# A change to a kernel

A Trainium2 kernel in Tile for eight cores. Each change is traced through the code before it is run; then its result is given, and at the end why.

## The inputs

From the reference program:

~~~python
kernel_name = 'mk_decoder_preln_d1_seqx_r8_f1216f'
~~~

The reference program's inputs, by name, type and shape, before any split over the cores:

~~~text
x: bfloat16 [8, 128, 128]
ctx_768: bfloat16 [8, 77, 96]
L0_attn_wq: bfloat16 [128, 1024]
L0_attn_wk_down: bfloat16 [128, 64]
L0_attn_wv_down: bfloat16 [128, 64]
L0_attn_wk_up: bfloat16 [32, 128]
L0_attn_wv_up: bfloat16 [32, 128]
L0_attn_wo: bfloat16 [1024, 128]
L0_xattn_Wq: bfloat16 [128, 1024]
L0_xattn_Wk: bfloat16 [96, 1024]
L0_xattn_Wv: bfloat16 [96, 1024]
L0_xattn_Wo: bfloat16 [1024, 128]
L0_xattn_bo: bfloat16 [128]
L0_ffn_up: bfloat16 [8, 256, 128]
L0_ffn_gate: bfloat16 [8, 256, 128]
L0_ffn_down: bfloat16 [8, 128, 256]
L0_ffn_router: bfloat16 [8, 128]
L0_ffn_w_up_s: bfloat16 [256, 128]
L0_ffn_w_gate_s: bfloat16 [256, 128]
L0_ffn_w_down_s: bfloat16 [128, 256]
~~~

## The kernel

This version passes the check below.

~~~python
from contextlib import ExitStack
from concourse import mybir
import concourse.bass as bass
SHARD = ("core_a", "core_b", "hbm")
F32, BF, F16 = mybir.dt.float32, mybir.dt.bfloat16, mybir.dt.float16
AF, ALU, AX = mybir.ActivationFunctionType, mybir.AluOpType, mybir.AxisListType
NEG = -1.0e30
def input_shard_spec():
    return {"x": (SHARD, None, None), "ctx_768": (SHARD, None, None)}
def kernel(tc, ins, outs):
    nc = tc.nc
    E = mybir.EngineType
    with tc.sbuf_pool(name="sb", bufs=1) as sb, tc.psum_pool(name="ps", bufs=1) as ps:
        with tc.manual_schedule(engines={E.PE, E.Activation, E.DVE, E.Pool, E.SP}):
            with ExitStack() as stack:
                _body(tc, nc, ins, outs[0], sb, ps, stack)
def _body(tc, nc, ins, out, sb, ps, stack):
    V, S, P, mm, tr = nc.vector, nc.scalar, nc.gpsimd, nc.tensor.matmul, nc.tensor.transpose
    def T(name, shape, dt):
        return sb.tile(shape, dt, name=name)
    cnt = [0]
    def bank(tag, dt=F32, pool=None):
        cnt[0] += 1
        n = 512 if dt == F32 else 1024
        return (pool or ps).tile([128, n], dt, name="ps%d" % cnt[0], tag="c", bufs=4)
    def warm(n, cols=512):
        pw = bank("c")
        for _ in range(n):
            mm(pw[:, :cols], onesb[:], onesb[:].unsqueeze(1).to_broadcast([128, cols // 128, 128]), start=True, stop=True)
    x_sb = T("x_sb", [128, 128], BF)
    wqT = T("wqT", [128, 8, 128], BF)
    ku = T("ku", [32, 128], BF)
    vu = T("vu", [32, 128], BF)
    kuT = T("kuT", [128, 32], BF)
    vuT = T("vuT", [128, 32], BF)
    WqT = T("WqT", [128, 8, 128], BF)
    upT = T("upT", [128, 1, 2048], BF)
    gtT = T("gtT", [128, 1, 2048], BF)
    dnT = T("dnT", [128, 2, 1024], BF)
    usT = T("usT", [128, 1, 256], BF)
    gsT = T("gsT", [128, 1, 256], BF)
    dsT = T("dsT", [128, 2, 128], BF)
    wkd = T("wkd", [128, 64], BF)
    wvd = T("wvd", [128, 64], BF)
    wo = T("wo", [128, 8, 128], BF)
    ctx = T("ctx", [77, 96], BF)
    Wk = T("Wk", [96, 1024], BF)
    Wv = T("Wv", [96, 1024], BF)
    Wo = T("Wo", [128, 8, 128], BF)
    bo = T("bo", [1, 128], BF)
    rt = T("rt", [8, 128], BF)
    ld = nc.sync.dma_start
    ldt = nc.sync.dma_start_transpose
    S.preload_act_table_set("natural_log_exp_and_others")
    ld(out=x_sb[:], in_=ins["x"][0, :, :])
    ldt(out=wqT[:], in_=ins["L0_attn_wq"][:, :])
    S.dma_start(out=ku[:], in_=ins["L0_attn_wk_up"][:, :])
    S.dma_start(out=wkd[:], in_=ins["L0_attn_wk_down"][:, :])
    S.dma_start(out=wvd[:], in_=ins["L0_attn_wv_down"][:, :])
    ld(out=ctx[:], in_=ins["ctx_768"][0, :, :])
    ld(out=Wk[:], in_=ins["L0_xattn_Wk"][:, :])
    ld(out=vu[:], in_=ins["L0_attn_wv_up"][:, :])
    ld(out=Wv[:], in_=ins["L0_xattn_Wv"][:, :])
    ldt(out=WqT[:], in_=ins["L0_xattn_Wq"][:, :])
    ld(out=wo[:], in_=ins["L0_attn_wo"][:, :].rearrange("(h d) c -> d h c", h=8))
    ld(out=Wo[:], in_=ins["L0_xattn_Wo"][:, :].rearrange("(h d) c -> d h c", h=8))
    ld(out=rt[:], in_=ins["L0_ffn_router"][:, :])
    ld(out=bo[:], in_=ins["L0_xattn_bo"][:].unsqueeze(0))
    ldt(out=gsT[:], in_=ins["L0_ffn_w_gate_s"][:, :])
    ldt(out=usT[:], in_=ins["L0_ffn_w_up_s"][:, :])
    ldt(out=gtT[:], in_=ins["L0_ffn_gate"][:, :, :].rearrange("e h c -> (e h) c"))
    ldt(out=upT[:], in_=ins["L0_ffn_up"][:, :, :].rearrange("e h c -> (e h) c"))
    ldt(out=dsT[:], in_=ins["L0_ffn_w_down_s"][:, :])
    ldt(out=dnT[:], in_=ins["L0_ffn_down"][:, :, :].rearrange("e c h -> (e c) h"))
    idf = T("idf", [128, 128], F32)
    idb = T("idb", [128, 128], BF)
    idh = T("idh", [128, 128], F16)
    mk = T("mk", [128, 4, 128], BF)
    onesf = T("onesf", [128, 128], F32)
    onesb = T("onesb", [128, 128], BF)
    eps = T("eps", [128, 1], F32)
    nhalf = T("nhalf", [128, 1], F32)
    iota8 = T("iota8", [128, 8], mybir.dt.uint32)
    idn = T("idn", [128, 128], BF)
    nmx = T("nmx", [128, 2, 4, 32], BF)
    V.memset(onesf[:], 1.0)
    V.memset(onesb[:], 1.0)
    V.memset(mk[:], 0.0)
    V.memset(eps[:], 1e-5)
    V.memset(nhalf[:], -0.5)
    V.memset(nmx[:], 0.0)
    P.affine_select(out=idf[:], in_=onesf[:], pattern=[[-1, 128]], compare_op=ALU.is_equal, fill=0.0, base=0, channel_multiplier=1)
    V.tensor_copy(idb[:], idf[:])
    V.tensor_copy(idh[:], idf[:])
    P.affine_select(out=mk[:, 0:2, :], in_=mk[:, 0:2, :], pattern=[[0, 2], [-1, 128]], compare_op=ALU.is_ge, fill=NEG, base=0, channel_multiplier=1)
    P.affine_select(out=mk[:, 2:4, :], in_=mk[:, 2:4, :], pattern=[[0, 2], [1, 128]], compare_op=ALU.is_ge, fill=NEG, base=0, channel_multiplier=-1)
    wkr = T("wkr", [128, 2, 4, 32], F32)
    wvf = T("wvf", [128, 64], F32)
    P.tensor_copy(wkr[:], wkd[:].rearrange("p (g l) -> p g l", g=2).unsqueeze(2).to_broadcast([128, 2, 4, 32]))
    P.tensor_copy(wvf[:], wvd[:])
    P.iota(iota8[:], pattern=[[1, 8]], base=0, channel_multiplier=0)
    P.tensor_scalar(idn[:], idf[:], NEG, 1.0, op0=ALU.mult, op1=ALU.mult)
    def stats(src, tag):
        st = T("st" + tag, [128, 6], F32)
        mv = T("mv" + tag, [128, 2], F32)
        V.bn_stats(st[:], src)
        V.bn_aggr(mv[:], st[:])
        return mv
    def rstd_act(mv, tag):
        l = T("lr" + tag, [128, 1], F32)
        r = T("r" + tag, [128, 1], F32)
        S.activation(l[:], mv[:, 1:2], AF.Ln, bias=eps[:, 0:1])
        S.activation(r[:], l[:], AF.Exp, scale=-0.5)
        return r
    cT = T("cT", [96, 77], BF)
    Khi = T("Khi", [128, 8, 77], F16)
    Klo = T("Klo", [128, 8, 77], F16)
    Vhi = T("Vhi", [128, 8, 77], F16)
    Vlo = T("Vlo", [128, 8, 77], F16)
    G = T("G", [128, 16, 77], F16)
    U = T("U", [77, 16, 128], F16)
    Wvo = T("Wvo", [128, 2, 128], F32)
    Wvc = T("Wvc", [128, 2, 128], F32)
    wsum = T("wsum", [128, 2], F32)
    rtT = T("rtT", [128, 8], F32)
    def copy(eng, o, i):
        (S.copy if eng is S else eng.tensor_copy)(o, i)
    evac = {}
    def f_cT(eng):
        pc = bank("c", BF)
        tr(pc[:96, :77], ctx[:], idb[:77, :77])
        copy(eng, cT[:], pc[:96, :77])
    rtm = T("rtm", [8, 1], F32)
    def f_rt():
        m = rtm
        rc = T("rtc", [8, 128], F32)
        P.tensor_scalar(m[:], m[:], 1.0 / 128, 1.0, op0=ALU.mult, op1=ALU.mult)
        P.tensor_scalar(rc[:], rt[:], m[:, 0:1], None, op0=ALU.subtract)
        return rc
    def f_rt2(rc):
        pc = bank("c")
        tr(pc[:, :8], rc[:], idf[:8, :8])
        evac["rt"] = lambda: S.copy(rtT[:], pc[:, :8])
    def f_KV(W_, hi, lo, half, eng=None, ceng=None):
        pk = bank("c")
        for i in range(4):
            c = half * 4 + i
            mm(pk[:, i * 77:i * 77 + 77], W_[:, c * 128:c * 128 + 128], cT[:], start=True, stop=True)
        sl = slice(half * 4, half * 4 + 4)
        v = pk[:, :308].rearrange("p (c j) -> p c j", c=4)
        cnt[0] += 1
        f = T("kv%d" % cnt[0], [128, 4, 77], F32)
        if eng is not P:
            S.copy(hi[:, sl, :], v)
        if eng is V:
            V.tensor_sub(lo[:, sl, :], v, hi[:, sl, :])
            return
        copy(ceng or S, f[:], v)
        if eng is P:
            P.tensor_copy(hi[:, sl, :], f[:])
        P.tensor_sub(lo[:, sl, :], f[:], hi[:, sl, :])
    def hd(b, i):
        return (b // 2) * 8 + 2 * i + (b % 2)
    def f_G(b, eng, pg, part=(0, 1, 2, 3)):
        for i in part:
            h = hd(b, i)
            s = slice(64 * (h % 2), 64 * (h % 2) + 64)
            o = pg[:, i * 77:i * 77 + 77]
            mm(o, WqT[s, h // 2, :], Khi[s, h // 2, :], start=True, stop=False)
            mm(o, WqT[s, h // 2, :], Klo[s, h // 2, :], start=False, stop=True)
        v = pg[:, :308].rearrange("p (c j) -> p c j", c=4)
        def ev(eng):
            if eng is S:
                S.mul(G[:, b * 4:b * 4 + 4, :], v, 0.125)
            else:
                V.tensor_scalar(G[:, b * 4:b * 4 + 4, :], v, 0.125, None, op0=ALU.mult)
        evac["G%d" % b] = ev
        if eng:
            ev(eng)
    def f_U(b, eng, pu, part=(0, 1, 2, 3)):
        for i in part:
            h = hd(b, i)
            s = slice(64 * (h % 2), 64 * (h % 2) + 64)
            o = pu[:77, i * 128:i * 128 + 128]
            mm(o, Vhi[s, h // 2, :], Wo[s, h // 2, :], start=True, stop=False)
            mm(o, Vlo[s, h // 2, :], Wo[s, h // 2, :], start=False, stop=True)
        def ev(eng):
            copy(eng, U[:, b * 4:b * 4 + 4, :], pu[:77, :].rearrange("p (c j) -> p c j", c=4))
        evac["U%d" % b] = ev
        if eng:
            ev(eng)
    def f_W():
        pW = bank("c")
        for h in range(8):
            mm(pW[32 * (h % 4):32 * (h % 4) + 32, (h // 4) * 128:(h // 4) * 128 + 128], vuT[:], wo[:, h, :], start=True, stop=True)
        V.tensor_copy(Wvo[:], pW[:, :256])
        V.tensor_reduce(wsum[:], Wvo[:], axis=AX.X, op=ALU.add)
        P.tensor_scalar(wsum[:], wsum[:], 1.0 / 128, 1.0, op0=ALU.mult, op1=ALU.mult)
        P.tensor_sub(Wvc[:], Wvo[:], wsum[:].unsqueeze(2).to_broadcast([128, 2, 128]))
    with tc.psum_pool(name="psA", bufs=1) as psA:
        pS = psA.tile([128, 4, 4, 128], F32, name="pS")
        warm(2)
        pku = bank("c", BF)
        def mask(h):
            mm(pS[:, h, :, :], idb[:], mk[:], start=True, stop=False, skip_group_check=True)
        mask(0)
        mask(1)
        mask(2)
        tr(pku[:, :32], ku[:], idb[:32, :32])
        warm(1)
        mv1 = stats(x_sb[:], "1")
        r1 = rstd_act(mv1, "1")
        ln1 = T("ln1", [128, 128], F32)
        V.tensor_scalar(ln1[:], x_sb[:], mv1[:, 0:1], r1[:, 0:1], op0=ALU.subtract, op1=ALU.mult)
        V.tensor_copy(kuT[:], pku[:, :32])
        pT = bank("c")
        tr(pT[:, :128], ln1[:], idf[:])
        lnT = T("lnT", [128, 128], F32)
        V.tensor_copy(lnT[:], pT[:, :128])
        pA = bank("c")
        for h in range(8):
            mm(pA[:, h * 32:h * 32 + 32], wqT[:, h, :], kuT[:], start=True, stop=True)
        A = T("A", [128, 256], F32)
        S.mul(A[:], pA[:, :256], 128.0 ** -0.5)
        mask(3)
        pk = bank("c")
        for g in range(2):
            mm(pk[:, g * 128:g * 128 + 128], wkr[:, g, :, :], lnT[:], start=True, stop=True)
        kT = T("kT", [128, 2, 128], F32)
        V.tensor_copy(kT[:], pk[:, 0:256])
        pq = bank("c")
        for g in range(2):
            mm(pq[:, g * 128:g * 128 + 128], A[:, g * 128:g * 128 + 128], lnT[:], start=True, stop=True)
        qT = T("qT", [128, 2, 128], F32)
        S.copy(qT[:], pq[:, 0:256])
        f_cT(V)
        pv = bank("c")
        mm(pv[:, :64], lnT[:], wvf[:], start=True, stop=True)
        vl = T("vl", [128, 64], F32)
        V.tensor_copy(vl[:], pv[:, :64])
        pvu = bank("c", BF)
        tr(pvu[:, :32], vu[:], idb[:32, :32])
        V.tensor_copy(vuT[:], pvu[:, :32])
        xc1 = T("xc1", [128, 128], F32)
        V.tensor_scalar(xc1[:], x_sb[:], mv1[:, 0:1], None, op0=ALU.subtract)
        for g in range(2):
            for h in range(4):
                s = slice(32 * h, 32 * h + 32)
                mm(pS[:, h, g, :], qT[s, g, :], kT[s, g, :], start=False, stop=True, skip_group_check=True)
        V.tensor_reduce(nmx[:, :, :, 0].rearrange("p g h -> p h g"), pS[:, :, 0:2, :], axis=AX.X, op=ALU.max, negate=True)
        f_KV(Wk, Khi, Klo, 0, S)
        f_KV(Wk, Khi, Klo, 1, V)
        f_KV(Wv, Vhi, Vlo, 0, P)
        pn = bank("c", BF)
        for g in range(2):
            tr(pn[:, g * 128:g * 128 + 128], nmx[:, g, :, :], idb[:])
        f_W()
        nmT = T("nmT", [128, 2, 128], BF)
        S.copy(nmT[:], pn[:, :256])
        for g in range(2):
            for h in range(4):
                s = slice(32 * h, 32 * h + 32)
                mm(pS[:, h, 2 + g, :], kT[s, g, :], qT[s, g, :], start=False, stop=True, skip_group_check=True)
        for g in range(2):
            for h in range(4):
                s = slice(32 * h, 32 * h + 32)
                mm(pS[:, h, 2 + g, :], onesb[s, :], nmT[s, g, :], start=False, stop=True, skip_group_check=True)
        PT = [T("PT%d" % g, [128, 4, 128], F32) for g in range(2)]
        for g in range(2):
            S.activation(PT[g][:], pS[:, :, 2 + g, :], AF.Exp)
        f_G(0, V, bank("c"))
        f_G(1, V, bank("c"))
        pT2 = bank("c")
        mm(pT2[:, :128], xc1[:], idf[:], start=True, stop=False)
        pden = [bank("c"), None]
    psB = stack.enter_context(tc.psum_pool(name="psB", bufs=1))
    def big(i):
        cnt[0] += 1
        return psB.tile([128, 512], F32, name="pb%d" % cnt[0], tag="B%d" % i, bufs=1)
    lden = T("lden", [128, 256], F32)
    rd = T("rd", [128, 256], F32)
    yT = T("yT", [128, 256], F32)
    pden[1] = big(0)
    py = [big(2), big(1)]
    def den(g):
        for h in range(4):
            mm(pden[g][32 * h:32 * h + 32, 0:128], onesf[:, 0:32], PT[g][:, h, :], start=True, stop=True)
    def ydot(g):
        for h in range(4):
            mm(py[g][32 * h:32 * h + 32, 0:128], vl[:, 32 * g:32 * g + 32], PT[g][:, h, :], start=True, stop=True)
    den(0)
    den(1)
    ydot(0)
    ydot(1)
    cs = [slice(0, 128), slice(128, 256)]
    for g in range(2):
        S.activation(lden[:, cs[g]], pden[g][:, 0:128], AF.Ln)
    for g in range(2):
        S.activation(rd[:, cs[g]], lden[:, cs[g]], AF.Exp, scale=-1.0)
        V.tensor_mul(yT[:, cs[g]], py[g][:, 0:128], rd[:, cs[g]])
    px1 = big(3)
    mm(px1[:, :128], idb[:], x_sb[:], start=True, stop=False)
    f_KV(Wv, Vhi, Vlo, 1, P, V)
    for g in range(2):
        mm(pT2[:, :128], Wvc[:, g, :], yT[:, cs[g]], start=False, stop=(g == 1))
    for g in range(2):
        mm(px1[:, :128], yT[:, cs[g]], Wvo[:, g, :], start=False, stop=(g == 1))
    pg2, pg3 = big(0), big(1)
    for i in range(4):
        f_G(2, None, pg2, (i,))
        f_G(3, None, pg3, (i,))
    V.tensor_reduce(rtm[:], rt[:], axis=AX.X, op=ALU.add)
    xh = T("xh", [128, 128], F16)
    xl = T("xl", [128, 128], F16)
    S.copy(xh[:], pT2[:, :128])
    V.tensor_sub(xl[:], pT2[:, :128], xh[:])
    mv2 = stats(px1[:, :128], "2")
    x1 = T("x1", [128, 128], F32)
    ve2 = T("ve2", [128, 1], F32)
    r2 = T("r2", [128, 1], F32)
    P.tensor_scalar(ve2[:], mv2[:, 1:2], 1e-5, 1.0, op0=ALU.add, op1=ALU.mult)
    P.tensor_tensor(r2[:], ve2[:], nhalf[:], op=ALU.pow)
    rc = f_rt()
    evac["G2"](S)
    evac["G3"](V)
    S.copy(x1[:], px1[:, :128])
    if True:
        nm2 = [T("nm2%d" % b, [128, 4], BF) for b in range(4)]
        P2 = [T("P2%d" % b, [128, 4, 77], F32) for b in range(4)]
        Pn = [T("Pn%d" % b, [128, 4, 77], F16) for b in range(4)]
        PT2 = [T("PT2%d" % b, [77, 4, 128], F16) for b in range(4)]
        den2 = [T("den%d" % b, [128, 4], F32) for b in range(4)]
        rden = [T("rden%d" % b, [128, 4], F32) for b in range(4)]
        pB = [big(2), bank("c"), big(0), big(1)]
        pu0, pu1 = bank("c"), bank("c")
        v4 = lambda t: t.rearrange("p (c j) -> p c j", c=4)
        def smm(b, lo):
            mm(pB[b][:, :308], (xl if lo else xh)[:], G[:, b * 4:b * 4 + 4, :], start=(lo == 0), stop=(lo == 1), skip_group_check=True)
        def mx(b):
            V.tensor_reduce(nm2[b][:], v4(pB[b][:, :308]), axis=AX.X, op=ALU.max, negate=True)
            mm(pB[b][:, :308], idb[:], nm2[b][:].unsqueeze(2).to_broadcast([128, 4, 77]), start=False, stop=True, skip_group_check=True)
            S.activation(P2[b][:], v4(pB[b][:, :308]), AF.Exp, scale=r2[:, 0:1])
        def upair(b0, t0, t1, part):
            for i in part:
                f_U(b0, None, t0, (i,))
                f_U(b0 + 1, None, t1, (i,))
        for b in range(4):
            smm(b, 0)
            smm(b, 1)
        mx(0)
        mx(1)
        upair(0, pu0, pu1, (0, 1))
        mx(2)
        upair(0, pu0, pu1, (2, 3))
        mx(3)
        pu2, pu3 = bank("c"), big(3)
        upair(2, pu2, pu3, range(4))
        f_rt2(rc)
        def mul(b, eng):
            eng.tensor_mul(Pn[b][:], P2[b][:], rden[b][:].unsqueeze(2).to_broadcast([128, 4, 77]))
        pts = {}
        def trs(b, eng):
            pts[b] = bank("c", F16) if b == 1 else psB.tile([128, 1024], F16, name="pts%d" % b, tag="B%d" % (2, 3, 0, 1)[b], bufs=1)
            for i in range(4):
                tr(pts[b][:77, i * 128:i * 128 + 128], Pn[b][:, i, :], idh[:])
            copy(eng, PT2[b][:], pts[b][:77, :512].rearrange("p (c j) -> p c j", c=4))
        def accu(b):
            for i in range(4):
                mm(px2[:, :128], PT2[b][:, i, :], U[:, b * 4 + i, :], start=False, stop=(b == 3 and i == 3))
        def dsum(b):
            V.tensor_reduce(den2[b][:], P2[b][:], axis=AX.X, op=ALU.add)
        def rcp(b):
            V.reciprocal(rden[b][:], den2[b][:])
        evac["U0"](S)
        evac["U1"](S)
        evac["U2"](S)
        dsum(0)
        rcp(0)
        dsum(1)
        mul(0, P)
        dsum(2)
        rcp(1)
        mul(1, P)
        dsum(3)
        rcp(2)
        rcp(3)
        mul(2, V)
        mul(3, V)
        trs(0, S)
        trs(1, V)
        px2 = bank("c")
        mm(px2[:, :128], idf[:], x1[:], start=True, stop=False)
        mm(px2[:, :128], onesb[0:1, :], bo[:], start=False, stop=False)
        evac["U3"](S)
        evac["rt"]()
        trs(2, V)
        trs(3, V)
        accu(0)
        accu(1)
        accu(2)
        accu(3)
        pw = big(1)
        for _ in range(4):
            mm(pw[:], onesb[:], onesb[:].unsqueeze(1).to_broadcast([128, 4, 128]), start=True, stop=True)
        x2 = T("x2", [128, 128], F32)
        mv3 = stats(px2[:, :128], "3")
        S.copy(x2[:], px2[:, :128])
        r3 = rstd_act(mv3, "3")
        S.preload_act_table_set("silu_and_others")
        pr = bank("c")
        tr(pr[:, :128], x2[:], idf[:])
        x3T = T("x3T", [128, 128], F32)
        ln3 = T("ln3", [128, 128], BF)
        V.tensor_scalar(ln3[:], x2[:], mv3[:, 0:1], r3[:, 0:1], op0=ALU.subtract, op1=ALU.mult)
        V.tensor_copy(x3T[:], pr[:, :128])
        warm(2)
        pl3 = bank("c", BF)
        l3T = T("l3T", [128, 128], BF)
        tr(pl3[:, :128], ln3[:], idb[:])
        V.tensor_copy(l3T[:], pl3[:, :128])
        pl = bank("c")
        mm(pl[:, :8], x3T[:], rtT[:], start=True, stop=True)
        mx8 = T("mx8", [128, 8], F32)
        ix8 = T("ix8", [128, 8], mybir.dt.uint32)
        nmk = T("nmk", [128, 8], BF)
        V.max(mx8[:], pl[:, :8])
        V.max_index(ix8[:], mx8[:], pl[:, :8])
        V.tensor_tensor(nmk[:], iota8[:], ix8[:, 0:1].to_broadcast([128, 8]), op=ALU.not_equal)
        every = T("every", [64, 8, 256], BF)
        ob = T("ob", [128, 128], BF)
        with tc.collective(replica_groups=[list(range(8))], shared_outs=[every[:]], sems=2) as cc:
            recv = cc.sems
            h_sb = T("h_sb", [128, 18, 128], BF)
            s_sb = T("s_sb", [128, 18, 128], BF)
            pss = bank("c")
            for j in range(2):
                mm(pss[:, j * 128:j * 128 + 128], gsT[:, 0, j * 128:j * 128 + 128], l3T[:], start=True, stop=True)
            for j in range(2):
                mm(pss[:, 256 + j * 128:256 + j * 128 + 128], usT[:, 0, j * 128:j * 128 + 128], l3T[:], start=True, stop=True)
            S.activation(s_sb[:, 16:18, :], pss[:, :256], AF.Silu)
            V.tensor_mul(h_sb[:, 16:18, :], s_sb[:, 16:18, :], pss[:, 256:512])
            pG = [big(b) for b in range(4)]
            def gate(b):
                for i in range(4):
                    c = b * 4 + i
                    mm(pG[b][:, i * 128:i * 128 + 128], gtT[:, 0, c * 128:c * 128 + 128], l3T[:], start=(i == 0), stop=False, skip_group_check=True)
            def up(b):
                pu = bank("c")
                for i in range(4):
                    c = b * 4 + i
                    mm(pu[:, i * 128:i * 128 + 128], upT[:, 0, c * 128:c * 128 + 128], l3T[:], start=True, stop=True)
                return pu
            def inj(b):
                for k in range(2):
                    e = b * 2 + k
                    mm(pG[b][:, 256 * k:256 * k + 256], nmk[:, e:e + 1].to_broadcast([128, 128]), idn[:].unsqueeze(1).to_broadcast([128, 2, 128]), start=False, stop=True, skip_group_check=True)
            def down(b):
                for i in range(4):
                    c = b * 4 + i
                    e, j = c // 2, c % 2
                    mm(po[:, :128], h_sb[:, c, :], dnT[:, j, e * 128:e * 128 + 128], start=False, stop=(c == 15))
            pU = [None] * 4
            gate(0)
            pU[0] = up(0)
            inj(0)
            gate(1)
            inj(1)
            pU[1] = up(1)
            gate(2)
            inj(2)
            pU[2] = up(2)
            gate(3)
            inj(3)
            pU[3] = up(3)
            for b in range(4):
                sl = slice(b * 4, b * 4 + 4)
                S.activation(s_sb[:, sl, :], pG[b][:], AF.Silu)
                V.tensor_mul(h_sb[:, sl, :], s_sb[:, sl, :], pU[b][:].rearrange("p (c j) -> p c j", c=4))
                if b == 0:
                    po = bank("c")
                    mm(po[:, :128], idf[:], x2[:], start=True, stop=False)
                    for j in range(2):
                        mm(po[:, :128], h_sb[:, 16 + j, :], dsT[:, j, :], start=False, stop=False)
                if b:
                    down(b - 1)
            down(3)
            V.tensor_copy(ob[:], po[:, :128])
            for k in range(2):
                cc.remote_dma_broadcast_einops(every[32 * k:32 * k + 32], ob[64 * k:64 * k + 64], remote_sem=recv[k], repeat="R (p two) f -> S p R (two f)", sizes={"two": 2})
            for k in range(2):
                cc.wait_inc(recv[k], 16, acquire=[every[32 * k:32 * k + 32]])
        for k in range(2):
            (nc.sync, S)[k].dma_start(out=out[:, 64 * k:64 * k + 64, :].rearrange("b (p two) c -> p b (two c)", two=2), in_=every[32 * k:32 * k + 32])
~~~

## The check

Each version is built for the chip and then run in the instruction-level simulator with its race detector on. The run must end, and the outputs must be finite and agree with the reference within bounds. A version can fail by a data race, a semaphore race, a deadlock, NaN or inf, wrong values, a read of memory that it has not written, or a refusal by the build. The simulator fills memory that was never written with NaN and refuses most reads of bytes that still belong to an earlier tile. Tile gives a tile its slot at its first write; tiles of one tag take their slots in the order in which the code first writes them, while other ready work may be reordered; a deadlock over slots is found when the kernel is built. The race detector takes semaphore waits and drains, with what follows from them, as order. Queue order serves between TensorE's matmuls and transposes, except in the row-tile case below; on another engine it does not order a compute instruction's write after an earlier compute instruction's read, whatever the distance. It also counts as data races, when nothing orders them, two engines on one PSUM bank and 32-partition quadrant, reads included; two matmuls from different row tiles of one tiling mode into one bank and quadrant; and two Pool instructions in which different Q7 cores both read or both write the same 16 partitions, the cores being counted from each operand's start partition. A wait on an engine's compute instruction covers its earlier compute instructions. Most reads of SBUF or PSUM bytes last written under another tensor's name are refused, padding included.

## Change 1, to the kernel above

~~~diff
--- before.py
+++ after.py
@@ -387,10 +387,10 @@
         mul(2, V)
         mul(3, V)
         trs(0, S)
-        trs(1, V)
         px2 = bank("c")
         mm(px2[:, :128], idf[:], x1[:], start=True, stop=False)
         mm(px2[:, :128], onesb[0:1, :], bo[:], start=False, stop=False)
+        trs(1, V)
         evac["U3"](S)
         evac["rt"]()
         trs(2, V)
@@ -400,7 +400,7 @@
         accu(2)
         accu(3)
         pw = big(1)
-        for _ in range(4):
+        for _ in range(3):
             mm(pw[:], onesb[:], onesb[:].unsqueeze(1).to_broadcast([128, 4, 128]), start=True, stop=True)
         x2 = T("x2", [128, 128], F32)
         mv3 = stats(px2[:, :128], "3")
@@ -411,7 +411,7 @@
         tr(pr[:, :128], x2[:], idf[:])
         x3T = T("x3T", [128, 128], F32)
         ln3 = T("ln3", [128, 128], BF)
-        V.tensor_scalar(ln3[:], x2[:], mv3[:, 0:1], r3[:, 0:1], op0=ALU.subtract, op1=ALU.mult)
+        V.tensor_scalar(ln3[:], px2[:, :128], mv3[:, 0:1], r3[:, 0:1], op0=ALU.subtract, op1=ALU.mult)
         V.tensor_copy(x3T[:], pr[:, :128])
         warm(2)
         pl3 = bank("c", BF)
@@ -450,10 +450,13 @@
                     c = b * 4 + i
                     mm(pu[:, i * 128:i * 128 + 128], upT[:, 0, c * 128:c * 128 + 128], l3T[:], start=True, stop=True)
                 return pu
-            def inj(b):
+            def inj(b0):
                 for k in range(2):
-                    e = b * 2 + k
-                    mm(pG[b][:, 256 * k:256 * k + 256], nmk[:, e:e + 1].to_broadcast([128, 128]), idn[:].unsqueeze(1).to_broadcast([128, 2, 128]), start=False, stop=True, skip_group_check=True)
+                    for r in range(2):
+                        for d in range(2):
+                            e, b, q = (b0 + d) * 2 + k, b0 + d, slice(64 * (r ^ d), 64 * (r ^ d) + 64)
+                            o = pG[b][:, 256 * k:256 * k + 256].rearrange("p (j t) -> p j t", j=2)[:, :, q]
+                            mm(o, nmk[q, e:e + 1].to_broadcast([64, 128]), idn[q, q].unsqueeze(1).to_broadcast([64, 2, 64]), start=False, stop=True, skip_group_check=True)
             def down(b):
                 for i in range(4):
                     c = b * 4 + i
@@ -461,21 +464,21 @@
                     mm(po[:, :128], h_sb[:, c, :], dnT[:, j, e * 128:e * 128 + 128], start=False, stop=(c == 15))
             pU = [None] * 4
             gate(0)
+            gate(1)
+            inj(0)
             pU[0] = up(0)
-            inj(0)
-            gate(1)
-            inj(1)
+            gate(2)
             pU[1] = up(1)
-            gate(2)
+            gate(3)
             inj(2)
             pU[2] = up(2)
-            gate(3)
-            inj(3)
             pU[3] = up(3)
             for b in range(4):
                 sl = slice(b * 4, b * 4 + 4)
                 S.activation(s_sb[:, sl, :], pG[b][:], AF.Silu)
-                V.tensor_mul(h_sb[:, sl, :], s_sb[:, sl, :], pU[b][:].rearrange("p (c j) -> p c j", c=4))
+                for i in ((0, 4),) if b < 3 else ((0, 2), (2, 4)):
+                    si = slice(b * 4 + i[0], b * 4 + i[1])
+                    V.tensor_mul(h_sb[:, si, :], s_sb[:, si, :], pU[b][:, 128 * i[0]:128 * i[1]].rearrange("p (c j) -> p c j", j=128))
                 if b == 0:
                     po = bank("c")
                     mm(po[:, :128], idf[:], x2[:], start=True, stop=False)
~~~

### Trace

1. The diff, hunk by hunk.
 a. `trs(1, V)` moves below the allocation of `px2` and its first two matmuls. It touches tag "c", with `pts[1]` and `px2` swapped in first-write order.
 b. The filler loop on `pw` (`big(1)`) goes from 4 matmuls to 3.
 c. `ln3` reads `px2[:, :128]` in PSUM in place of `x2`.
 d. `inj(b)` becomes `inj(b0)`. It covers banks `pG[b0]` and `pG[b0+1]` with matmuls over 64-partition slices `q`, written to 64-column pieces.
 e. The gate/up/inj order changes. `inj` is called only with 0 and 2.
 f. The `h_sb` multiply for `b == 3` is split into two.

2. Hunk a, slots of tag "c" (4 bufs). First writes around it run: `pT2`, `pden[0]`, the `f_KV(Wv, ..., 1, ...)` bank, `pB[1]`, `pu0`, `pu1`, `pu2`, the `f_rt2` bank. Call the slots of `pu0`, `pu1`, `pu2` and the `f_rt2` bank 0, 1, 2, 3.
 Before the change `pts[1]` took slot 0 (after `evac["U0"]`) and `px2` slot 1 (after `evac["U1"]`). Now `px2` takes 0 and `pts[1]` takes 1.
 Can PE wait for something that comes behind it? `evac["U0"](S)`, `evac["U1"](S)` and `evac["U2"](S)` stand on the Activation queue ahead of the copy in `trs(0, S)`, and they need only the `upair` matmuls, which PE issued earlier. `x1` comes from `S.copy(x1[:], px1[:, :128])`, far earlier. `Pn[1]` comes from `mul(1, P)`, already issued. No cycle is found.
 The next "c" tiles are `pr` (slot 2, freed by `evac["U2"]`), the `warm(2)` bank, `pl3` and `pl`.
 The last reader of `px2` is now `ln3`. The transpose into `pl3` reads `ln3` anyway, so waiting for that reader would add nothing.

3. Hunk a, accumulation. `px2` opens with `start=True` in its own bank. The transposes of `trs(1, V)` go to another bank, so the bits they clear are not those of `px2`. `accu(0)` to `accu(3)` then add with `start=False`. This closes.

4. Hunk b. `pw` has no reader, and each matmul has `start=True, stop=True`. Three in place of four changes no data and no slot.

5. Hunk c. Does VectorE's read of `px2` meet ScalarE's read of the same bank in `S.copy(x2[:], px2[:, :128])`? The Trainium skill's PSUM page counts even two reads by different engines on one bank and quadrant as a collision.
 `ln3` takes `r3[:, 0:1]`, the output of the `Exp` in `rstd_act(mv3, "3")`, which follows the `S.copy` on the Activation queue. The wait on that `Exp` covers the earlier copy. The other side, `stats(px2[:, :128], "3")`, is also on VectorE; the copy against it involves the same instructions, in the same order, as before, and same-bank pairs of two engines in one tensor are serialised by the framework.
 The values are those of the fp32 copy. One PSUM tensor input with two pointer scalars in SBUF is legal, and the bf16 output lies in SBUF. The hunk closes.

6. Hunk d, the arithmetic. For `b0 = 0`, `k = 0`:
 - r=0, d=0: e=0, b=0, q=0:64.
 - r=0, d=1: e=2, b=1, q=64:128.
 - r=1, d=0: e=0, b=0, q=64:128.
 - r=1, d=1: e=2, b=1, q=0:64.
 For `k = 1` the pattern repeats with e=1, 3, 1, 3 on columns 256 to 511. For `b0 = 2`, e runs over 4, 6, 5, 7 in banks 2 and 3.
 The old product gave column t the value `nmk[t, e] * NEG`, since `idn` is diagonal. The new one contracts only over rows `q` and writes only columns `q` of each 128-column block, where the diagonal block `idn[q, q]` holds the same entries. Both halves of both blocks are covered once.
 Shapes: lhsT [64, 128], rhs [64, 2, 64], output [128, 2, 64]. Operands start at partition 0 or 64, both operands alike. 64-row contractions on such slices already occur in `f_G`. Values and legality close.

7. Hunk d, accumulation bits. `gate(b)` sets the bits of the whole bank: i=0 clears it, then four matmuls write 128 columns each. In the new order `gate(0)` and `gate(1)` precede `inj(0)`, and `gate(2)` and `gate(3)` precede `inj(2)`. All injections therefore add onto set bits.

8. Hunk d, row tiles. The contraction rows 0:64 and 64:128 place the matmuls in row tiles 0 and 64 of one 64-row tiling mode. Each output has 128 partitions, so it touches all four quadrants. Which writes share a bank? Sequence for `inj(0)`:
 1. row 0 → pG[0]
 2. row 64 → pG[1]
 3. row 64 → pG[0]
 4. row 0 → pG[1]
 5. row 0 → pG[0]
 6. row 64 → pG[1]
 7. row 64 → pG[0]
 8. row 0 → pG[1]
 Writes 1 and 3 go to one bank and the same quadrants from different row tiles; so do 2 and 4, 3 and 5, 4 and 6. The XOR `r ^ d` separates only adjacent matmuls by bank.

9. Does anything order 1 before 3? Write 3 follows 2 in row tile 64, but 2 is not ordered after 1, since they lie in different row tiles. The operands `nmk`, `idn` are read-only here, so no semaphore wait is needed between them, and no instruction of another engine stands between. The full-array matmuls (`gate`, `up`) lie before or after the eight, not among them.
 Could the framework add a wait for the same-bank pair? It gives two TensorE instructions queue order only. The Trainium skill's PSUM page says that different row tiles may not access one bank at the same time and that software must synchronise them.
 Could in-order completion save it? The Trainium skill's TensorE page states that matmuls start and complete in program order, so write 3 may well land after 1 on the chip. That is not an order the check accepts: queue order serves between TensorE instructions except across row tiles, and two matmuls from different row tiles of one tiling mode into one bank and quadrant are counted as a race. The disjoint columns do not help, because the rule goes by bank and quadrant.

10. Is the same pattern present elsewhere? The scores `mm(pS[:, h, g, :], qT[s, g, :], ...)` use row tile 32h, and `pS[:, h]` is 512 fp32, one bank per row tile. `f_G` and `f_U` use h % 2 = b % 2, so each output bank sees a single row tile. The bias matmul into `px2` has K=1 beside K=128, another tiling mode. Only the new `inj` mixes two row tiles of one mode in a bank.

11. Hunk e, tag "c". First writes remain `pss`, `pU[0]`, `pU[1]`, `pU[2]`, `pU[3]`, `po`. `pU[3]` needs at most `pl` and `pss` released, both by readers already issued. `po` comes after the `b == 0` multiply frees `pU[0]`. No cycle.

12. Hunk f. For `b == 3`, slices 12:14 and 14:16 match columns 0:256 and 256:512 of `pU[3]`, with c = 2 inferred from j = 128. `down(3)` reads both after both writes. This closes.

13. Weighing. Slots, values, bits, bounds and the PSUM read of `ln3` all close. The one fault is in `inj`: row tiles 0 and 64 both write `pG[b]` with nothing but the queue between them, on every schedule. The forecast is a data race at the injections, first between writes 1 and 3 (or 2 and 4) of `inj(0)`. The remaining doubt is whether the detector gives credit for the matmul that stands between them.

Verdict before the run: it fails with a data race (chance of passing: 15 in 100).

### Result

The version failed with a data race.

~~~text
concourse.bass_interp.WorkerRaceCondition: Worker process crashed during simulation: 1 (exit code 1), 2 (exit code 1), 3 (exit code 1), 4 (exit code 1), 5 (exit code 1), 6 (exit code 1), 7 (exit code 1), 8 (exit code 1)
Worker 1 raised bass_rust.PsumBankConflict: PSUM bank conflict (core 0): PE WRITE(pb48_629) and the earlier PE WRITE(pb48_629) both use PSUM bank 4, partitions 0-31, and nothing orders them: the earlier instruction is PE instruction #409 and engine PE is only synchronized with PE instructions through #383. PSUM collision: two Tensor Engine matmuls from different row tiles (stationary operands at SBUF partitions 0 and 64, tiling mode 64x128) write the same PSUM bank quadrant (partitions 0-127 and 0-127) without ordering. The PE array runs different row tiles of one tiling mode concurrently; on  [cut]
Prior Instruction I-641 :  PE Matmult out=[dt.float32@pb48_629_set:[[512, 128], [128, 2], [1, 64]]] in=[dt.bfloat16@idn_154_set:[[128, 64], [0, 2], [1, 64]], dt.bfloat16@nmk_611_set:[[8, 64], [0, 128]]] start_tensor_calc=False stop_tensor_calc=True tile_size=(64, 128) tile_position=(0, 0) ldweights=False  layer=timed_kernel
Current Instruction I-643 :  PE Matmult out=[dt.float32@pb48_629_set+64:[[512, 128], [128, 2], [1, 64]]] in=[dt.bfloat16@idn_154_set+8256:[[128, 64], [0, 2], [1, 64]], dt.bfloat16@nmk_611_set+512:[[8, 64], [0, 128]]] start_tensor_calc=False stop_tensor_calc=True tile_size=(64, 128) tile_position=(64, 0) ldweights=False  layer=timed_kernel
Prior Instruction Traceback:
File "kernel.py", line 16, in kernel
_body(tc, nc, ins, outs[0], sb, ps, stack)
File "kernel.py", line 468, in _body
inj(0)
File "kernel.py", line 459, in inj
mm(o, nmk[q, e:e + 1].to_broadcast([64, 128]), idn[q, q].unsqueeze(1).to_broadcast([64, 2, 
~~~

## Trying a fix

Steps 8 and 9 found this: I-641 (row tile 0) and I-643 (row tile 64) are writes 1 and 3 of `inj(0)`, in PSUM bank 4, unordered. Giving each bank one 64-token half leaves it one row tile and keeps the two tiles concurrent.

~~~diff
--- before.py
+++ after.py
@@ -444,5 +444,7 @@
                 for i in range(4):
                     c = b * 4 + i
-                    mm(pG[b][:, i * 128:i * 128 + 128], gtT[:, 0, c * 128:c * 128 + 128], l3T[:], start=(i == 0), stop=False, skip_group_check=True)
+                    for d in range(2):
+                        o = (b % 2) * 256 + i * 64
+                        mm(pG[b - b % 2 + d][:, o:o + 64], gtT[:, 0, c * 128:c * 128 + 128], l3T[:, 64 * d:64 * d + 64], start=(b % 2 == 0 and i == 0), stop=False, skip_group_check=True)
             def up(b):
                 pu = bank("c")
@@ -452,10 +454,8 @@
                 return pu
             def inj(b0):
-                for k in range(2):
-                    for r in range(2):
-                        for d in range(2):
-                            e, b, q = (b0 + d) * 2 + k, b0 + d, slice(64 * (r ^ d), 64 * (r ^ d) + 64)
-                            o = pG[b][:, 256 * k:256 * k + 256].rearrange("p (j t) -> p j t", j=2)[:, :, q]
-                            mm(o, nmk[q, e:e + 1].to_broadcast([64, 128]), idn[q, q].unsqueeze(1).to_broadcast([64, 2, 64]), start=False, stop=True, skip_group_check=True)
+                for k in range(4):
+                    for d in range(2):
+                        e, q = b0 * 2 + k, slice(64 * d, 64 * d + 64)
+                        mm(pG[b0 + d][:, 128 * k:128 * k + 128], nmk[q, e:e + 1].to_broadcast([64, 128]), idn[q, q].unsqueeze(1).to_broadcast([64, 2, 64]), start=False, stop=True, skip_group_check=True)
             def down(b):
                 for i in range(4):
@@ -476,5 +476,7 @@
             for b in range(4):
                 sl = slice(b * 4, b * 4 + 4)
-                S.activation(s_sb[:, sl, :], pG[b][:], AF.Silu)
+                if b % 2 == 0:
+                    for d in range(2):
+                        S.activation(s_sb[:, b * 4:b * 4 + 8, 64 * d:64 * d + 64], pG[b + d][:].rearrange("p (c t) -> p c t", t=64), AF.Silu)
                 for i in ((0, 4),) if b < 3 else ((0, 2), (2, 4)):
                     si = slice(b * 4 + i[0], b * 4 + i[1])
~~~

Bank `pG[b0]` receives only row tile 0 during injection and `pG[b0 + 1]` only row tile 64. Each holds eight chunks of 64 tokens, 512 columns, opened once by the even gate. Both Silu reads precede the pair's multiplies, and no tag or slot order changes. The new risks are the chunk indexing and the strided `s_sb` output; both work out on paper, so a pass is likely. Chance of passing: 88 in 100.

The patched version passed the check.

The pass confirms that the eight injections of each pair raise no race once each bank meets one row tile, and that the values hold; the patched version was not run on a chip. It cures the fault and keeps the 64-row split. It gives up the single 128-column gate matmul per chunk, 32 of 64 columns replacing 16, and the first multiply of each pair now waits for two Silu reads. No hunk was tested alone.

## Why change 1 failed

The check decides it: queue order does not serve between different row tiles of one tiling mode, and the conflict goes by bank and quadrant, so disjoint columns do not help. Before the change each `inj` matmul contracted over all 128 partitions, so no two row tiles met in a bank.

The PSUM page cited in step 9 makes software responsible for such writes and reports error 1004 measured at 4 or more fp32 columns per matmul. Whether this alternating sequence really overlaps in time on a chip was not run, so harm there is possible but not shown.

The trace in hindsight. Steps 8 and 9 decided it, and recounting the eight matmuls gives the banks and row tiles listed there.

A sentence of step 8 is wrong: the step ends by crediting the XOR `r ^ d` with separating adjacent matmuls by bank, but the bank comes from `b0 + d`, and `r ^ d` picks the row tile. The sequence listed there and the verdict are unaffected.

The result settles the doubt left in step 13: the matmul standing between the pair earns no credit. The trace named no second fault. The patched version keeps the moved `trs(1, V)`, the PSUM read in `ln3`, the gate/up/inj order and the split multiply, and it passed, so closing those was sound for the check.

To carry over. When a change splits a contraction into slices of 32 or 64 rows, list for each PSUM bank the row tile of every matmul that writes it. Two different row tiles of one tiling mode in one bank and quadrant need an order beyond the queue, such as a semaphore wait, and alternating with another bank or using disjoint columns does not supply one.
